# A change to a kernel

A Trainium2 kernel in raw Bass. Each change is traced through the code before it is run; then its result is given, and at the end why.

## The inputs

From the reference program:

~~~python
kernel_name = 'mk_xattn_ffn_d2_seqx_r8_f35d84'
~~~

The reference program's inputs, by name, type and shape:

~~~text
x: float32 [32, 128, 128]
ctx_1024: float32 [32, 77, 128]
L0_xattn_Wq: float32 [128, 128]
L0_xattn_bq: float32 [128]
L0_xattn_Wk: float32 [128, 128]
L0_xattn_bk: float32 [128]
L0_xattn_Wv: float32 [128, 128]
L0_xattn_bv: float32 [128]
L0_xattn_Wo: float32 [128, 128]
L0_xattn_bo: float32 [128]
L0_ffn_Wg: float32 [128, 16]
L0_ffn_w1: float32 [16, 128, 512]
L0_ffn_w2: float32 [16, 512, 128]
L1_ffn_W_up: float32 [512, 128]
L1_ffn_W_down: float32 [128, 512]
L1_ffn_W_q: float32 [512, 128]
L1_ffn_keys: float32 [4, 64, 2, 64]
L1_ffn_down_embed: float32 [512, 128]
L1_ffn_up_embed: float32 [512, 128]
~~~

## The kernel

This version passes the check below. Parts that the changes do not touch are left out, as marked.

~~~python
from contextlib import ExitStack
import numpy as np
import concourse.bass as bass
from concourse import mybir
F32 = mybir.dt.float32
BF16 = mybir.dt.bfloat16
U32 = mybir.dt.uint32
ALU = mybir.AluOpType
ACT = mybir.ActivationFunctionType
AXX = mybir.AxisListType.X
P = 128
D = 128
NT = 32
# ... lines 14 to 19 left out
DH = D // HEADS_A
KJ = TK // HEADS_A
KA = KJ * HEADS_A
NE = 16
CAP = NT * P // NE
F = 512
FC = F // P
NBUF = 4
HP = 4
NK = 64
TOP = 8
PE_N = 512
XI = PE_N // NK
LATE = 4
SUMS = TOP + (TOP - 1) * LATE
DENSE = XI * NK
WIDE = DENSE + SUMS
# ... lines 37 to 42 stand in the diff
class Steps:
    def __init__(self, eng, sem):
        self.eng, self.sem, self.n = eng, sem, 0
    def turn(self):
        self.eng.sem_clear(self.sem)
        self.n = 0
    def mark(self, ins):
        ins.then_inc(self.sem, 1)
        self.n += 1
        return self.n
    def need(self, n):
        self.eng.wait_ge(self.sem, n)
    def __call__(self, ins):
        self.need(self.mark(ins))
def program(nc, a):
    with ExitStack() as ctx:
        def sb(name, shape, dt=F32):
# ... lines 60 to 62 left out
        banks = ctx.enter_context(nc.psum_tensor("banks", [P, 8 * 512], F32))
        bank = [banks[:, n * 512:(n + 1) * 512] for n in range(8)]
        two = range(2)
# ... lines 66 to 70 left out
        before = sb("before", [P, P], BF16)
# ... lines 72 to 81 left out
        pp = [arena[:, 2 + p, 0:HP * WIDE].rearrange("p (h w) -> p h w", h=HP) for p in two]
# ... lines 83 to 100 left out
        w_down_t = sb("w_down_t", [P, FC, D])
        down_t = sb("down_t", [P, PE_N])
# ... lines 103 to 105 left out
        z1 = sb("z1", [P, 2 * HP * NK])
# ... lines 107 to 149 left out
        first = [sb(f"first{p}", [P, HP, 3 * TOP]) for p in two]
        sim_y = [sb(f"sim_y{p}", [P, HP - 1, NK]) for p in two]
        picked_all = sb("picked", [P, 2, HP * WIDE])
        picked = [picked_all[:, p, :].rearrange("p (h w) -> p h w", h=HP) for p in two]
        made_x = picked_all[:, :, :].rearrange("p o w -> p (o w)")[:, 0:NT * D].rearrange("p (n d) -> p n d", n=NT)
        xt = [sb(f"xt{p}", [P, P]) for p in two]
        h1 = [sb(f"h1{p}", [P, FC, P]) for p in two]
# ... lines 157 to 185 left out
        (down_mm, xt3_mm, xt3_ready, cxh_ready, sim_mm, sim_ready, score_mm, up_mm, h1_ready, near_ready, vv_ready,
         best_ready, own_ready, bexp_ready, norm_ready, pp_ready, picked_ready, weighed, silu_ready, tail_ready, wt_mm,
         out_mm, x4_ready) = map(sem, (
            "down_mm xt3_mm xt3_ready cxh_ready sim_mm sim_ready score_mm up_mm h1_ready near_ready vv_ready "
            "best_ready own_ready bexp_ready norm_ready pp_ready picked_ready weighed silu_ready tail_ready wt_mm "
            "out_mm x4_ready").split())
        xt_in = [sem(f"xt_in{p}") for p in two]
        wt_ready = [sem(f"wt_ready{p}") for p in two]
# ... lines 194 to 197 left out
        def results(p):
            return bank[4 * p + 3][:, P:P + D]
        def top_y(p):
            return sims(p)[:, 0][:, :, 0:TOP]
        def most(p):
# ... lines 203 to 207 left out
        FIRST = 0
# ... lines 209 to 221 left out
        def _(sp):
            begin(sp, (*x_in, *xe_in, *y_out, *xt_in), 16)
            def load_blocks(i):
                for p in two:
                    sp.wait_ge(x_in[p], 16 + 32 * i)
                    sp.dma_start(x_all[:, bass.ds(i * TT + p * BT, BT), :],
                                 x_rows[:, bass.ds(i * TT + p * BT, BT), :]).then_inc(x_in[p], 16)
                    sp.dma_start(ctx_t[:, bass.ds(i * TT + p * BT, BT), :],
# ... lines 230 to 232 left out
            sp.dma_start(wq1[:, :, :], a["w_q"].rearrange("(c q) d -> q c d", q=P)).then_inc(wts_z, 16)
            sp.dma_start(keys1[:, :, :], a["keys"]).then_inc(wts_z, 16)
            for b in range(NBUF):
                load_expert(sp, b, b)
            sp.dma_start(ctx_nat[:, :, :], a["ctx"].rearrange("b k d -> k b d")).then_inc(ctx_in, 16)
            for t, src in ((w_up_t[:, :], a["w_up_t"]), (w_down_t[:, :, :], a["w_down_t"].rearrange("(c i) d -> i c d", c=FC)),
                           (down_t[:, :], a["down_t"]), (up_e[:, :, :], a["up_e"].rearrange("(c i) d -> i c d", c=FC))):
                sp.dma_start(t, src).then_inc(wts_d, 16)
            with sp.Fori(2, NI) as i:
                load_blocks(i)
            for n in two:
                for p in two:
                    sp.wait_ge(scattered[n][p], 16 * BT * (NI // 2))
            def load_slots(i, b):
                sp.wait_ge(xe_in[b], 16 + 16 * i)
                sp.dma_start(xe[b][:, :, :],
                             a["slots"][bass.ds(i * NBUF * CAP + b * CAP, CAP), :].rearrange("(s p) d -> p s d", p=P)
                             ).then_inc(xe_in[b], 16)
            def experts(i, more):
                for b in range(NBUF):
                    if more:
                        sp.wait_ge(xet_mm, 1 + NBUF * i + b + 1)
                        load_slots(i + 1, b)
                    sp.wait_ge(y_ready, 1 + NBUF * i + b + 1)
                    sp.dma_start(a["made"][bass.ds(i * NBUF * CAP + b * CAP, CAP), :].rearrange("(s p) d -> p s d", p=P),
                                 ye[b % 2][:, :, :]).then_inc(y_out[b % 2], 16)
                    if more:
                        load_expert(sp, i * NBUF + NBUF + b, b)
            for b in range(NBUF):
                load_slots(0, b)
            with sp.Fori(0, NE // NBUF - 1) as i:
                experts(i, True)
# ... lines 265 to 271 stand in the diff
            def store_d(i):
                for p in two:
                    sp.wait_ge(x4_ready, 1 + 2 * i + p + 1)
# ... lines 275 to 281 stand in the diff
                load_d(i)
                store_d(i - 2)
            store_d(NT // 2 - 2)
            store_d(NT // 2 - 1)
            for p in two:
                sp.wait_ge(stored[p], 16 * (NT // 2))
        @block.gpsimd
        def _(pool):
            step = Steps(pool, pool_steps)
            step(pool.memset(ident[:, :], 0.0))
            step(pool.affine_select(out=ident[:, :], in_=ident[:, :], compare_op=ALU.not_equal, fill=1.0, base=0,
                                    pattern=[[-1, P]], channel_multiplier=1))
            hm = head_mask[:, :].rearrange("p (j h) -> p j h", j=KJ)
            step(pool.memset(head_mask[:, :], 1.0))
            step(pool.affine_select(out=hm, in_=hm, compare_op=ALU.is_ge, fill=0.0, base=0,
                                    pattern=[[0, KJ], [-DH, HEADS_A]], channel_multiplier=1))
            step(pool.affine_select(out=hm, in_=hm, compare_op=ALU.is_ge, fill=0.0, base=DH - 1,
# ... lines 299 to 315 left out
            def roots1(i):
# ... lines 317 to 321 left out
                step(pool.tensor_tensor(nb[:, :], mv[:, :, 0], rstd[:, :], ALU.mult))
                pool.tensor_scalar(nb[:, :], nb[:, :], -1.0, None, ALU.mult).then_inc(rstd1_ready, 1)
            def roots2(i):
# ... lines 325 to 329 left out
                step(pool.tensor_tensor(nb2[:, :], mv2[:, :, 0], rstd2[:, :], ALU.mult))
                pool.tensor_scalar(nb2[:, :], nb2[:, :], -1.0, None, ALU.mult).then_inc(rstd2_ready, 1)
# ... lines 332 to 338 left out
            def rows(i):
                tiles = slice(i * TT, i * TT + TT)
# ... lines 341 to 343 left out
                step(pool.tensor_scalar(row_f[:, :], e_less[:, :], float(CAP), float(NE * CAP), ALU.mult, ALU.add))
                step(pool.tensor_tensor(gather_row[:, tiles], row_f[:, :], loc[:, :], ALU.add))
                step(pool.tensor_tensor(row_f[:, :], gather_row[:, tiles], dump_row[:, tiles], ALU.subtract))
                step(pool.tensor_tensor(row_f[:, :], row_f[:, :], valid[:, :], ALU.mult))
# ... lines 348 to 381 left out
            def biases3(g):
# ... lines 383 to 386 left out
                step(pool.tensor_tensor(cnb[p][:, :], cmv3[p][:, :, 0], crstd[p][:, :], ALU.mult))
                pool.tensor_scalar(cnb[p][:, :], cnb[p][:, :], -1.0, None, ALU.mult).then_inc(crstd3_ready, 1)
            for p in two:
                pool.wait_ge(y_out[p], 16 + 16 * (NE // 2))
            hold(pool, made_row_ready, 1)
            gathers(0)
            gathers(1)
            gathers(2)
            gathers(3)
            for g in range(NB):
                biases3(g)
                if g + 4 < NB:
                    gathers(g + 4)
            def sums(i, p):
                pool.wait_ge(near_ready, 2 * i + p + 1)
                pool.tensor_tensor(vv[p][:, 0:HP - 1, 0:DENSE].rearrange("p h (i j) -> p h i j", i=XI),
# ... lines 403 to 419 stand in the diff
            for h in LAST_HEADS:
                pool.tensor_tensor(pp[1][:, h, :], pp[1][:, h, :], picked[1][:, h, :], ALU.mult).then_inc(weighed, 1)
        @block.scalar
        def _(act):
            begin(act, (*wt_ready, xet_ready, h1_ready))
            for t, name in ((wk_t, "wk_t"), (wv_t, "wv_t")):
                act.dma_start(t[:, :], a[name]).then_inc(wts_kv, 16)
            for t, src in ((bk[:, :], a["bk"].rearrange("(e o) -> e o", o=1)), (bv[:, :], a["bv"].rearrange("(e o) -> e o", o=1))):
                act.dma_start(t, src).then_inc(wts_kv, 16)
            for t, src in ((wq[:, :], a["wq"]), (wo_t[:, :], a["wo_t"]), (bq[:, :], a["bq"].rearrange("(e o) -> e o", o=1)),
                           (wg[:, :], a["wg"]),
                           (bo_rows[:, :], a["bo"].rearrange("(o e) -> o e", o=1).broadcast_to([KA, D]))):
                act.dma_start(t, src).then_inc(wts_a, 16)
            def copy(done, dst, src):
                act.activation(dst, src, ACT.Copy).then_inc(done, 1)
            def normalise(first, dst, scale, bias, done):
                for t in range(BT):
                    ins = act.activation(dst[:, t, :], x_all[:, first + t, :], ACT.Identity,
# ... lines 438 to 454 left out
            def exps(i, p):
                act.wait_ge(shift_ready, 2 * i + p + 1)
                act.activation(attn[p][:, :, :], attn[p][:, :, :], ACT.Exp, scale=DH ** -0.5).then_inc(exp_ready, 1)
# ... lines 458 to 472 left out
            def choice_exps(i):
                act.wait_ge(lshift_ready, i + 1)
                act.activation(lexp[:, :, :], lexp[:, :, :], ACT.Exp).then_inc(lexp_ready, 1)
            def turn(i, j, more):
                exps(i, 0)
                if j is not None:
                    slot_rows(j, 1)
                probabilities_out(i, 0)
                exps(i, 1)
                probabilities_out(i, 1)
                attended_out(i, 0)
                if more:
                    normalised(i + 1, 0)
                    normalised(i + 1, 1)
                attended_out(i, 1)
                if j is not None:
                    choice_exps(j)
                if more:
                    keys_out(i + 1, 0)
                    tokens_out(i + 1, 0)
                    keys_out(i + 1, 1)
                slot_rows(i, 0)
                if more:
                    tokens_out(i + 1, 1)
# ... lines 497 to 502 left out
            for i in range(NI):
                turn(i, i - 1 if i else None, i + 1 < NI)
# ... lines 505 to 509 left out
            with act.Fori(0, NE // NBUF) as i:
# ... lines 511 to 531 left out
            def roots2(g):
# ... lines 533 to 537 left out
                act.activation(cscale[p][:, :], cve2[p][:, :], ACT.Exp, scale=-0.5).then_inc(crstd2_ready, 1)
            def roots3(g):
# ... lines 540 to 544 left out
                act.activation(crstd[p][:, :], cve3[p][:, :], ACT.Exp, scale=-0.5).then_inc(croot3_ready, 1)
            def exps(g):
                p = g % 2
                act.wait_ge(crstd2_ready, g + 1)
                act.wait_ge(cbias_ready, g + 1)
                if g >= 2:
                    act.wait_ge(x3_ready, g - 1)
                for t in range(BT):
                    ins = act.activation(sc[p][:, t, :], sc[p][:, t, :], ACT.Exp, bias=cbias[p][:, t:t + 1],
                                         scale=cscale[p][:, t:t + 1], accum_out=csum[p][:, t:t + 1])
                ins.then_inc(cexp_ready, 1)
# ... lines 556 to 572 left out
            exps(0)
# ... lines 574 to 576 left out
            exps(1)
            tokens_out(2)
            probabilities_out(1)
            for g in range(NB - 2):
                roots3(g)
                roots2(g + 2)
                last_tokens(g)
                exps(g + 2)
                if g + 3 < NB:
                    tokens_out(g + 3)
                last_tokens_out(g)
                probabilities_out(g + 2)
            roots3(NB - 2)
            last_tokens(NB - 2)
            last_tokens_out(NB - 2)
            def similarities(i, p):
                act.wait_ge(sim_mm, 2 * i + p + 1)
                if i is not FIRST:
                    act.wait_ge(vv_ready, 2 * i - 2 + p + 1)
                act.activation(first[p][:, :, TOP:2 * TOP], sims(p)[:, 0, :, NK - XI:NK], ACT.Copy)
# ... lines 597 to 602 stand in the diff
                for p in two:
                    act.wait_ge(best_ready, 1 + 2 * i + p + 1)
                    act.activation(bexp[p][:, :, :], best[p][:, :, :], ACT.Exp).then_inc(bexp_ready, 1)
            def exps(i, p):
                act.wait_ge(best_ready, 1 + 2 * i + p + 1)
                if i is not FIRST:
                    act.wait_ge(wt_mm, 2 * i - 2 + p + 1)
                act.wait_ge(vv_ready, 2 * i + p + 1)
                act.wait_ge(own_ready, 2 * i + p + 1)
# ... lines 612 to 634 stand in the diff
                silus(i, 0)
# ... lines 636 to 655 stand in the diff
        @block.tensor
        def _(pe):
            begin(pe, (xet_mm, h_mm, y_mm, up_mm))
            pe.wait_ge(consts, 1)
            def tile(i, p, t):
                return x_all[:, i * TT + p * BT + t, :]
            def keys_values(i, p):
                blk = slice(i * TT + p * BT, i * TT + p * BT + BT)
                pe.wait_ge(x_in[p], 16 + 32 * i + 32)
                if i:
                    pe.wait_ge(u_ready, 2 * (i - 1) + p + 1)
                kv = bank[p][:, :].rearrange("p (v b k) -> p v b k", v=2, b=BT)
                pe.matmul(kv[:, 0], wk_t[:, :], ctx_t[:, blk, 0:KA], start=True, stop=True)
                pe.matmul(kv[:, 1], wv_t[:, :], ctx_t[:, blk, 0:KA], start=True, stop=True).then_inc(kv_mm, 1)
            def projected_keys(i, p):
                pe.wait_ge(km_ready, 2 * i + p + 1)
                pe.wait_ge(vm_ready, 2 * i + p + 1)
# ... lines 673 to 686 left out
            def scores(i, p):
                pe.wait_ge(xnt_ready, 2 * i + p + 1)
                pe.wait_ge(g_ready, 2 * i + p + 1)
                pe.wait_ge(wg_ready, 1)
                pe.matmul(bank[2 + p][:, 0:BT * KA], bq_rows[:, :], km[p][:, :, :].rearrange("p b k -> p (b k)"),
                          start=True, stop=False)
                for t in range(BT):
                    ins = pe.matmul(bank[2 + p][:, t * KA:(t + 1) * KA], xn_t[p][:, t, :], gk[p][:, t, :],
                                    start=False, stop=t == BT - 1)
                ins.then_inc(sc_mm, 1)
# ... lines 697 to 725 left out
            def places(i):
# ... lines 727 to 729 left out
                for t in range(TT - 1):
                    left = TT - 1 - t
                    pe.matmul(o[:, (t + 1) * NE:].rearrange("p (b e) -> p b e", b=left), ones_bf[:, :],
                              onehot[:, t:t + 1, :].broadcast_to([P, left, NE]), start=False, stop=False)
                if i:
                    pe.wait_ge(carry_ready, i)
                pe.matmul(o.rearrange("p (b e) -> p b e", b=TT), ones_bf[:, :],
                          carry[:, :].unsqueeze(1).broadcast_to([P, TT, NE]), start=False, stop=True).then_inc(loc_mm, 1)
# ... lines 738 to 747 left out
            def turn(i, j, more):
                scores(i, 0)
                if j is not None:
                    places(j)
                values(i, 0)
                scores(i, 1)
                probabilities_t(i, 0)
                values(i, 1)
                attention(i, 0)
                if more:
                    keys_values(i + 1, 0)
                probabilities_t(i, 1)
                attended_t(i, 0)
                if more:
                    keys_values(i + 1, 1)
                attention(i, 1)
                if more:
                    projected_keys(i + 1, 0)
                logits(i, 0)
                attended_t(i, 1)
                if more:
                    projected_keys(i + 1, 1)
                    tokens_t(i + 1, 0)
                logits(i, 1)
                if more:
                    tokens_t(i + 1, 1)
            for i in range(NI):
                turn(i, i - 1 if i else None, i + 1 < NI)
# ... lines 776 to 779 left out
            for s in two:
                for h in range(HP):
                    c, lo = s * 2 + h // 2, (h % 2) * NK
                    ins = pe.matmul(bank[1 + 4 * (h % 2)][:, c * NK:(c + 1) * NK], wq1[lo:lo + NK, c, :],
                                    keys1[lo:lo + NK, c, :], start=True, stop=True, skip_group_check=True)
# ... lines 785 to 791 left out
            with pe.Fori(0, NE // NBUF) as i:
# ... lines 793 to 798 left out
                def hidden(b):
                    pe.wait_ge(w_in[b], 32 * i + 32)
                    pe.wait_ge(xet_ready, 1 + NBUF * i + b + 1)
                    for c in range(FC):
                        ins = pe.matmul(bank[2 + 2 * (b % 2) + c // 2][:, (c % 2) * CAP:(c % 2 + 1) * CAP],
                                        w1[b][:, c * P:(c + 1) * P], xe_t[b % 2][:, :], start=True, stop=True)
                    ins.then_inc(h_mm, 1)
# ... lines 806 to 816 left out
                hidden(0)
                hidden(1)
                for b in range(2, NBUF):
                    slots_t(b)
                    make(b - 2)
                    hidden(b)
# ... lines 823 to 835 left out
            def scores(g):
                p = g % 2
                pe.wait_ge(cxnt_ready, g + 1)
                if g >= 2:
                    pe.wait_ge(cmax_ready, g - 1)
                for t in range(BT):
                    ins = pe.matmul(bank[4 * p + 1][:, t * TK:(t + 1) * TK], xn_t[p][:, t, :], ctx_t[:, g * BT + t, :],
                                    start=True, stop=True)
                ins.then_inc(csc_mm, 1)
# ... lines 845 to 866 left out
                    ins = pe.transpose(bank[4 * p + 3][:, t * P:(t + 1) * P], xh[p][:, t, :], ident[:, :])
                ins.then_inc(xt3_mm, 1)
            tokens_t(0)
            scores(0)
            tokens_t(1)
            probabilities_t(0)
            scores(1)
            for g in range(NB - 1):
                attention(g)
                if g:
                    last_tokens_t(g - 1)
                if g + 2 < NB:
                    tokens_t(g + 2)
                probabilities_t(g + 1)
                if g + 2 < NB:
                    scores(g + 2)
# ... lines 883 to 905 stand in the diff
                    pe.wait_ge(x4_ready, 1 + 2 * i - 2 + p + 1)
# ... lines 907 to 913 stand in the diff
                    pe.wait_ge(h1_ready, 1 + 2 * j + 2 + p + 1)
                for c in range(FC):
                    for h in range(HP):
                        n = P - 1 if c == FC - 1 and h > 0 else P
                        ins = pe.matmul(bank[4 * p][0:n, c * P:(c + 1) * P], pp[p][:, h, c * P:c * P + n], ident[:, :],
                                        is_transpose=True, start=h == 0, stop=h == HP - 1)
                ins.then_inc(wt_mm, 1)
            def add_experts(j, p, more=True):
                pe.wait_ge(wt_ready[p], 1 + j + 1)
                if more:
                    pe.wait_ge(picked_ready, 1 + 2 * j + 2 + p + 1)
# ... lines 925 to 959 stand in the diff
                for c in range(FC):
                    if h == 0 and c == FC - 1:
                        pe.wait_ge(tail_ready, NT)
                    rows = P - 1 if c == FC - 1 and h > 0 else P
                    ins = pe.matmul(bank[4][0:rows, c * P:(c + 1) * P], pp[1][:, h, c * P:c * P + rows], ident[:, :],
                                    is_transpose=True, start=False, stop=n == HP - 1, skip_group_check=True)
            ins.then_inc(wt_mm, 1)
            for p in two:
                add_experts(NT // 2 - 1, p, more=False)
        @block.vector
        def _(dve):
            begin(dve, (y_ready, x4_ready, best_ready, picked_ready))
            step = Steps(dve, dve_steps)
            def own_tile(i, p, t):
                return x_all[:, i * TT + p * BT + t, :]
            def own_statistics(i, p, bn, mv, done):
# ... lines 976 to 986 left out
            def keys_values(i, p):
# ... lines 988 to 992 left out
                for v, (dst, bias, done) in enumerate(((km, bk, km_ready), (vm, bv, vm_ready))):
                    dve.scalar_tensor_tensor(out=dst[p][:, :, :], in0=kv[:, v], scalar=bias[:, 0:1],
                                             in1=head_mask[:, :].unsqueeze(1).broadcast_to([P, BT, KA]),
                                             op0=ALU.add, op1=ALU.mult).then_inc(done, 1)
            def values(i, p):
# ... lines 998 to 1000 left out
                dve.scalar_tensor_tensor(out=uv[p][:, :, :], in0=bo_rows[:, :].unsqueeze(1).broadcast_to([KA, BT, D]),
                                         scalar=1.0 / HEADS_A,
                                         in1=bank[p][0:KA, :].rearrange("p (b d) -> p b d", b=BT),
                                         op0=ALU.mult, op1=ALU.add).then_inc(u_ready, 1)
            def shift(i, p):
# ... lines 1006 to 1011 left out
                dve.tensor_tensor(attn[p][:, :, :].rearrange("p b (j h) -> p b j h", j=KJ), s,
                                  m.unsqueeze(2).broadcast_to([P, BT, KJ, HEADS_A]), ALU.subtract).then_inc(shift_ready, 1)
            def divide(i, p):
# ... lines 1015 to 1019 left out
                dve.tensor_tensor(s, s, m.unsqueeze(2).broadcast_to([P, BT, KJ, HEADS_A]), ALU.mult).then_inc(attn_ready, 1)
# ... lines 1021 to 1029 left out
            def choices(i):
                lg = bank[7][:, 0:TT * NE].rearrange("p (b e) -> p b e", b=TT)
                numbers = expert_less[:, :].unsqueeze(1).broadcast_to([P, TT, NE])
# ... lines 1033 to 1037 left out
                step(dve.tensor_tensor(logit[:, :, :], lg, lmax[:, :].unsqueeze(2).broadcast_to([P, TT, NE]), ALU.subtract))
                step(dve.scalar_tensor_tensor(out=place[:, :, :], in0=logit[:, :, :], scalar=0.0, in1=numbers,
                                              op0=ALU.is_ge, op1=ALU.mult))
                step(dve.tensor_reduce(e_less[:, :], place[:, :, :], AXX, ALU.min))
                dve.tensor_tensor(onehot[:, :, :], numbers, e_less[:, :].unsqueeze(2).broadcast_to([P, TT, NE]),
                                  ALU.is_equal).then_inc(oh_ready, 1)
            def choice_shift(i):
# ... lines 1045 to 1047 left out
                dve.tensor_tensor(lexp[:, :, :], logit[:, :, :], rstd2[:, :].unsqueeze(2).broadcast_to([P, TT, NE]),
                                  ALU.mult).then_inc(lshift_ready, 1)
            def locations(i):
# ... lines 1051 to 1054 left out
                dve.tensor_tensor(place[:, :, :], onehot[:, :, :],
                                  bank[7][:, 256:256 + TT * NE].rearrange("p (b e) -> p b e", b=TT),
                                  ALU.mult).then_inc(loc_read, 1)
                dve.wait_ge(loc_read, i + 1)
                dve.tensor_reduce(loc[:, :], place[:, :, :], AXX, ALU.add).then_inc(loc_ready, 1)
            def gates(i):
# ... lines 1061 to 1064 left out
                step(dve.tensor_tensor(gate[:, i * TT:i * TT + TT], lsum[:, :], valid[:, :], ALU.mult))
            def turn(i, j, more):
                shift(i, 0)
                if j is not None:
                    locations(j)
                divide(i, 0)
                values(i, 0)
                shift(i, 1)
                if more:
                    statistics1(i + 1, 0)
                divide(i, 1)
                add_attention(i, 0)
                values(i, 1)
                statistics2(i, 0)
                if more:
                    keys_values(i + 1, 0)
                add_attention(i, 1)
                if more:
                    keys_values(i + 1, 1)
                statistics2(i, 1)
                if i + 2 < NI:
                    statistics1(i + 2, 1)
                if j is not None:
                    gates(j)
                choices(i)
                choice_shift(i)
            step.turn()
# ... lines 1092 to 1096 left out
            dve.tensor_copy(bq_rows[:, :], bq[:, :].broadcast_to([P, P])).then_inc(wg_ready, 1)
# ... lines 1098 to 1102 left out
            for i in range(NI):
                turn(i, i - 1 if i else None, i + 1 < NI)
            locations(NI - 1)
            dve.wait_ge(z_mm, 2 * HP)
            for r in two:
                put = z1[:, :].rearrange("p (c r k) -> p c r k", c=HP, r=2)[:, :, r]
# ... lines 1109 to 1113 left out
            with dve.Fori(0, NE // NBUF) as i:
# ... lines 1115 to 1133 left out
            def combine(g):
                dve.wait_ge(gathered[g], 16 * BT)
                for n in range(g * BT, g * BT + BT):
                    ins = dve.scalar_tensor_tensor(out=tile(n), in0=made_x[:, n, :], scalar=gate[:, n:n + 1],
                                                   in1=tile(n), op0=ALU.mult, op1=ALU.add)
# ... lines 1139 to 1157 left out
            def maximum(g):
# ... lines 1159 to 1162 left out
                step(dve.tensor_tensor(sc[p][:, :, :], bank[4 * p + 1][:, 0:BT * TK].rearrange("p (b k) -> p b k", b=BT),
                                       causal[:, :].unsqueeze(1).broadcast_to([P, BT, TK]), ALU.add))
                dve.tensor_reduce(cmax[p][:, :], sc[p][:, :, :], AXX, ALU.max, negate=True).then_inc(cmax_ready, 1)
            def biases(g):
# ... lines 1167 to 1169 left out
                dve.tensor_tensor(cbias[p][:, :], cmax[p][:, :], cscale[p][:, :], ALU.mult).then_inc(cbias_ready, 1)
# ... lines 1171 to 1174 left out
            def add_attention(g):
                p = g % 2
                dve.wait_ge(co_mm, g + 1)
                for t in range(BT):
                    n = g * BT + t
                    ins = dve.scalar_tensor_tensor(out=tile(n), in0=bank[4 * p + 3][:, t * D:(t + 1) * D],
                                                   scalar=csum[p][:, t:t + 1], in1=tile(n), op0=ALU.mult, op1=ALU.add)
                ins.then_inc(x3_ready, 1)
            step.turn()
# ... lines 1184 to 1205 left out
            def near_tops(i, p):
                hold(dve, sim_ready, 2 * i + p + 1)
                for h in range(HP):
                    ins = dve.max(first[p][:, h, 0:TOP], sims(p)[:, 0, h, 0:NK - XI])
                step(ins)
                for h in range(HP):
                    ins = dve.max(top_y(p)[:, h, :], sims(p)[:, 1, h, :])
                for h in range(HP):
                    ins = dve.max(first[p][:, h, 2 * TOP:3 * TOP], first[p][:, h, 0:2 * TOP])
                step(ins)
                step(dve.tensor_tensor(most(p), first[p][:, :, 2 * TOP], top_y(p)[:, :, 0], ALU.add))
                dve.tensor_tensor(near[p][:, :, :], first[p][:, :, :], most(p).unsqueeze(2).broadcast_to([P, HP, 3 * TOP]),
                                  ALU.subtract).then_inc(near_ready, 1)
            def own_sums(i, p):
                dve.wait_ge(near_ready, 2 * i + p + 1)
                dve.tensor_tensor(vv[p][:, HP - 1, 0:DENSE].rearrange("p (i j) -> p i j", i=XI),
                                  near[p][:, HP - 1, TOP:2 * TOP].unsqueeze(2).broadcast_to([P, XI, NK]),
                                  sims(p)[:, 1, HP - 1, :].unsqueeze(1).broadcast_to([P, XI, NK]),
                                  ALU.add).then_inc(own_ready, 1)
            def best_pairs(i, p):
                dve.wait_ge(near_ready, 2 * i + p + 1)
                top = top_y(p)
                dst = vv[p][:, :, DENSE:ROOM].rearrange("p h (s w) -> p h s w", s=2)
                firsts = near[p][:, :, :].rearrange("p h (s k) -> p h s k", s=3)[:, :, 0:3:2]
                dve.tensor_tensor(dst[:, :, :, 0:TOP], firsts[:, :, :, 0:1].broadcast_to([P, HP, 2, TOP]),
                                  top.unsqueeze(2).broadcast_to([P, HP, 2, TOP]), ALU.add)
                for s in two:
                    ins = dve.tensor_tensor(dst[:, :, s, TOP:SUMS].rearrange("p h (r c) -> p h r c", c=LATE),
                                            firsts[:, :, s, 1:TOP].unsqueeze(3).broadcast_to([P, HP, TOP - 1, LATE]),
                                            top[:, :, 0:LATE].unsqueeze(2).broadcast_to([P, HP, TOP - 1, LATE]), ALU.add)
                step(ins)
                for h in range(HP):
                    ins = dve.max(best[p][:, h, :], vv[p][:, h, WIDE:ROOM])
                ins.then_inc(best_ready, 1)
            def pick(i, p):
                dve.wait_ge(best_ready, 1 + 2 * i + p + 1)
                dve.wait_ge(vv_ready, 2 * i + p + 1)
                dve.wait_ge(own_ready, 2 * i + p + 1)
                dve.wait_ge(score_mm, 2 * i + p + 1)
                for h in range(HP):
                    ins = dve.scalar_tensor_tensor(out=picked[p][:, h, :], in0=vv[p][:, h, 0:WIDE],
                                                   scalar=best[p][:, h, TOP - 1:TOP], in1=scores_of(p),
                                                   op0=ALU.is_ge, op1=ALU.mult)
                ins.then_inc(picked_ready, 1)
            def norms(i, p):
                dve.wait_ge(bexp_ready, 2 * i + p + 1)
                step(dve.tensor_reduce(bsum[p][:, :], bexp[p][:, :, :], AXX, ALU.add))
                dve.reciprocal(bsum[p][:, :], bsum[p][:, :]).then_inc(norm_ready, 1)
            def tail(j, p, last=None):
                dve.wait_ge(silu_ready, 2 * j + p + 1 if last is None else NT + HP - 1)
                dve.tensor_reduce(pp[p][:, 0, PE_N - 1:PE_N], pp[p][:, :, PE_N - 1:WIDE], mybir.AxisListType.XY, ALU.add
                                  ).then_inc(tail_ready, 1)
            def result(j, p):
                dve.wait_ge(out_mm, 2 * j + p + 1)
                xs = x_all[:, bass.ds(2 * j + p, 1), :].rearrange("p o d -> p (o d)")
# ... lines 1261 to 1296 stand in the diff
            result(NT // 2 - 1, 1)
def kernel(**inputs):
    from concourse import bacc
    from concourse.bass_utils import run_bass_kernel_spmd
    i = {name: np.asarray(value) for name, value in inputs.items()}
    keys = i["L1_ffn_keys"].transpose(2, 0, 3, 1)
    keys = keys.reshape(2, HP // 2, 2 * NK, NK).reshape(HP, P, NK).transpose(1, 0, 2)
    arrays = {
        "x": i["x"], "ctx": i["ctx_1024"], "ctx_t": i["ctx_1024"].transpose(2, 0, 1),
        "wq": i["L0_xattn_Wq"], "wk_t": i["L0_xattn_Wk"].T, "wv_t": i["L0_xattn_Wv"].T, "wo_t": i["L0_xattn_Wo"].T,
        "bq": i["L0_xattn_bq"], "bk": i["L0_xattn_bk"], "bv": i["L0_xattn_bv"], "bo": i["L0_xattn_bo"],
        "wg": i["L0_ffn_Wg"], "w1": i["L0_ffn_w1"], "w2": i["L0_ffn_w2"],
        "w_up_t": i["L1_ffn_W_up"].T, "w_down_t": i["L1_ffn_W_down"].T, "w_q": i["L1_ffn_W_q"], "keys": keys,
        "down_t": i["L1_ffn_down_embed"].T, "up_e": i["L1_ffn_up_embed"],
    }
    arrays = {name: np.ascontiguousarray(value) for name, value in arrays.items()}
# ... lines 1313 to 1318 left out
    return run_bass_kernel_spmd(nc, [arrays], core_ids=[0]).results[0]["out"]
~~~

## The check

Each version is built for the chip and then run in the instruction-level simulator with its race detector on. The run must end, and the outputs must be finite and agree with the reference within bounds. A version can fail by a data race, a semaphore race, a deadlock, NaN or inf, wrong values, a read of memory that it has not written, or a refusal by the build. The simulator fills memory that was never written with NaN and refuses most reads of bytes that still belong to an earlier tile. The race detector takes semaphore waits and drains, with what follows from them, as order. Queue order serves between TensorE's matmuls and transposes, except in the row-tile case below; on another engine it does not order a compute instruction's write after an earlier compute instruction's read, whatever the distance. It also counts as data races, when nothing orders them, two engines on one PSUM bank and 32-partition quadrant, reads included; two matmuls from different row tiles of one tiling mode into one bank and quadrant; and two Pool instructions in which different Q7 cores both read or both write the same 16 partitions, the cores being counted from each operand's start partition. A wait on an engine's compute instruction covers its earlier compute instructions. Most reads of SBUF or PSUM bytes last written under another tensor's name are refused, padding included.

## Change 1, to the kernel above

~~~diff
--- before.py
+++ after.py
@@ -37,6 +37,7 @@
 ROOM = WIDE + SUMS
 HD = 1
 LAST_HEADS = (1, 2, 3, 0)
+HALVES = (slice(0, HP // 2), slice(HP // 2, HP))
 EPS = 1e-5
 MASKED = -1e30
 DUMP = NT * P
@@ -265,7 +266,8 @@
             experts(NE // NBUF - 1, False)
             def load_d(i):
                 for p in two:
-                    sp.wait_ge(up_mm, 1 + 2 * i)
+                    if i is not FIRST:
+                        sp.wait_ge(score_mm, 2 * i - 2 + p + 1)
                     sp.wait_ge(xt_in[p], 16 + 16 * i)
                     sp.dma_start(xt[p][:, :], x3_t[:, bass.ds(i * 2 + p, 1), :].rearrange("d o t -> d (o t)")
                                  ).then_inc(xt_in[p], 16)
@@ -275,7 +277,7 @@
                     sp.dma_start(out_rows[:, bass.ds(i * 2 + p, 1), :],
                                  x_all[:, bass.ds(i * 2 + p, 1), :]).then_inc(stored[p], 16)
             sp.wait_ge(xt3_ready, 1)
-            load_d(0)
+            load_d(FIRST)
             load_d(1)
             sp.wait_ge(xt3_ready, NB)
             with sp.Fori(2, NT // 2) as i:
@@ -403,17 +405,18 @@
                                    near[p][:, 0:HP - 1, TOP:2 * TOP].unsqueeze(3).broadcast_to([P, HP - 1, XI, NK]),
                                    sim_y[p][:, :, :].unsqueeze(2).broadcast_to([P, HP - 1, XI, NK]),
                                    ALU.add).then_inc(vv_ready, 1)
-            def weigh(i, p):
+            def weigh(i, p, heads=slice(0, HP)):
                 pool.wait_ge(pp_ready, 2 * i + p + 1)
                 pool.wait_ge(picked_ready, 1 + 2 * i + p + 1)
-                pool.tensor_tensor(pp[p][:, :, :], pp[p][:, :, :], picked[p][:, :, :], ALU.mult).then_inc(weighed, 1)
+                pool.tensor_tensor(pp[p][:, heads, :], pp[p][:, heads, :], picked[p][:, heads, :], ALU.mult).then_inc(weighed, 1)
+            sums(0, 0)
+            sums(0, 1)
             with pool.Fori(0, NT // 2 - 1) as i:
-                sums(i, 0)
-                sums(i, 1)
                 weigh(i, 0)
-                weigh(i, 1)
-            sums(NT // 2 - 1, 0)
-            sums(NT // 2 - 1, 1)
+                for heads in HALVES:
+                    weigh(i, 1, heads)
+                sums(i + 1, 0)
+                sums(i + 1, 1)
             weigh(NT // 2 - 1, 0)
             pool.wait_ge(pp_ready, NT)
             pool.wait_ge(picked_ready, 1 + NT)
@@ -597,6 +600,8 @@
                 copy(sim_ready, sim_y[p][:, :, :], sims(p)[:, 1, 0:HP - 1])
             def hidden(i, p):
                 act.wait_ge(up_mm, 1 + 2 * i + p + 1)
+                if i is not FIRST:
+                    act.wait_ge(down_mm, 2 * i - 2 + p + 1)
                 act.activation(h1[p][:, :, :], bank[4 * p][:, :].rearrange("p (c t) -> p c t", c=FC), ACT.Silu
                                ).then_inc(h1_ready, 1)
             def best_exps(i):
@@ -612,23 +617,21 @@
                 act.activation(pp[p][:, :, :], vv[p][:, :, 0:WIDE], ACT.Exp).then_inc(pp_ready, 1)
             def silus(i, p):
                 act.wait_ge(norm_ready, 2 * i + p + 1)
-                act.wait_ge(weighed, 2 * i + p + 1)
                 for h in range(HP):
+                    if h == 0 or p and h == HP // 2:
+                        act.wait_ge(weighed, 3 * i + p + 1 + (1 if h else 0))
                     ins = act.activation(pp[p][:, h, :], pp[p][:, h, :], ACT.Silu, scale=bsum[p][:, h:h + 1])
                 ins.then_inc(silu_ready, 1)
             def weights_out(i, p):
                 act.wait_ge(wt_mm, 2 * i + p + 1)
                 copy(wt_ready[p], w_t[p][:, :, :], bank[4 * p][:, :].rearrange("p (c t) -> p c t", c=FC))
-            def turn(i, j, more):
+            def turn(i, j, more, most=True):
                 if j is not None:
-                    silus(j, 1)
-                exps(i, 0)
+                    weights_out(j, 0)
                 best_exps(i)
                 if j is not None:
-                    weights_out(j, 0)
                     weights_out(j, 1)
                 if more:
-                    similarities(i + 1, 0)
                     similarities(i + 1, 1)
                 exps(i, 1)
                 act.preload_act_table(ACT.Silu)
@@ -636,20 +639,29 @@
                 if more:
                     hidden(i + 1, 0)
                     hidden(i + 1, 1)
-            similarities(0, 0)
-            similarities(0, 1)
+                    silus(i, 1)
+                    act.preload_act_table(ACT.Exp)
+                    exps(i + 1, 0)
+                    if most:
+                        similarities(i + 2, 0)
+            similarities(FIRST, 0)
+            similarities(FIRST, 1)
             roots3(NB - 1)
             last_tokens(NB - 1)
             last_tokens_out(NB - 1)
-            hidden(0, 0)
-            hidden(0, 1)
+            hidden(FIRST, 0)
+            hidden(FIRST, 1)
+            act.preload_act_table(ACT.Exp)
+            exps(FIRST, 0)
+            similarities(1, 0)
             turn(0, None, True)
-            with act.Fori(1, NT // 2 - 1) as i:
+            with act.Fori(1, NT // 2 - 2) as i:
                 turn(i, i - 1, True)
+            turn(NT // 2 - 2, NT // 2 - 3, True, most=False)
             turn(NT // 2 - 1, NT // 2 - 2, False)
             act.wait_ge(norm_ready, NT)
             for n, h in enumerate(LAST_HEADS):
-                act.wait_ge(weighed, NT + n)
+                act.wait_ge(weighed, 3 * (NT // 2 - 1) + 2 + n)
                 act.activation(pp[1][:, h, :], pp[1][:, h, :], ACT.Silu, scale=bsum[1][:, h:h + 1]).then_inc(silu_ready, 1)
             weights_out(NT // 2 - 1, 0)
             weights_out(NT // 2 - 1, 1)
@@ -883,23 +895,30 @@
             attention(NB - 1)
             last_tokens_t(NB - 2)
             pe.wait_ge(wts_d, 64)
-            def keys(i):
-                for p in two:
-                    pe.wait_ge(xt_in[p], 32 + 16 * i)
-                    pe.wait_ge(best_ready, 1 + 2 * i - 2 + p + 1 if i is not FIRST else 1)
-                    pe.matmul(bank[4 * p + 1][:, :], xt[p][:, :], z1[:, :], start=True, stop=True).then_inc(sim_mm, 1)
-            def up(i, p):
-                pe.wait_ge(h1_ready, 1 + 2 * i - 2 + p + 1 if i is not FIRST else 1)
+            def keys(i, p):
+                pe.wait_ge(xt_in[p], 32 + 16 * i)
+                if i is not FIRST:
+                    pe.wait_ge(best_ready, 1 + 2 * i - 2 + p + 1)
+                    pe.wait_ge(own_ready, 2 * i - 2 + p + 1)
+                pe.matmul(bank[4 * p + 1][:, :], xt[p][:, :], z1[:, :], start=True, stop=True).then_inc(sim_mm, 1)
+            def up(i, p, j=None):
+                if j is not None:
+                    pe.wait_ge(wt_ready[p], 1 + j + 1)
                 for c in range(FC):
                     ins = pe.matmul(bank[4 * p][:, c * P:(c + 1) * P], w_up_t[:, c * P:(c + 1) * P], xt[p][:, :],
                                     start=True, stop=True)
                 ins.then_inc(up_mm, 1)
             def scores(i, p):
-                pe.wait_ge(picked_ready, 1 + 2 * i - 2 + p + 1 if i is not FIRST else 1)
-                pe.matmul(bank[4 * p + 2][:, :], xt[p][:, :], down_t[:, :], start=True, stop=True)
+                if i is not FIRST:
+                    pe.wait_ge(picked_ready, 1 + 2 * i - 2 + p + 1)
+                ins = pe.matmul(bank[4 * p + 2][:, :], xt[p][:, :], down_t[:, :], start=True, stop=True)
+                if i is not FIRST:
+                    ins.then_inc(score_mm, 1)
             def last_scores(p, first=False):
-                pe.matmul(bank[4 * p + 3][:, 0:SUMS], xt[p][:, :], down_t[:, PE_N - 1:PE_N].broadcast_to([P, SUMS]),
-                          start=first, stop=True, skip_group_check=True).then_inc(score_mm, 1)
+                ins = pe.matmul(bank[4 * p + 3][:, 0:SUMS], xt[p][:, :], down_t[:, PE_N - 1:PE_N].broadcast_to([P, SUMS]),
+                                start=first, stop=True, skip_group_check=True)
+                if first:
+                    ins.then_inc(score_mm, 1)
             def down(i, p):
                 pe.wait_ge(h1_ready, 1 + 2 * i + p + 1)
                 if i is not FIRST:
@@ -907,7 +926,8 @@
                 else:
                     pe.wait_ge(picked_ready, 1 + p + 1)
                 for c in range(FC):
-                    pe.matmul(results(p), h1[p][:, c, :], w_down_t[:, c, :], start=c == 0, stop=False)
+                    ins = pe.matmul(results(p), h1[p][:, c, :], w_down_t[:, c, :], start=c == 0, stop=False)
+                ins.then_inc(down_mm, 1)
             def back(j, p, more=True):
                 pe.wait_ge(tail_ready, 2 * j + p + 1)
                 if more:
@@ -925,35 +945,45 @@
                 for c in range(FC):
                     ins = pe.matmul(results(p), w_t[p][:, c, :], up_e[:, c, :], start=False, stop=c == FC - 1)
                 ins.then_inc(out_mm, 1)
-            def turn(i, j, more):
-                if j is not None:
-                    back(j, 0)
-                    back(j, 1)
-                if more:
-                    keys(i + 1)
+            def turn(i, j, more, most=True):
+                if more:
+                    up(i + 1, 0, j)
                 if j is not None:
                     add_experts(j, 0)
                     add_experts(j, 1)
+                if more:
+                    up(i + 1, 1, j)
                 for p in two:
                     down(i, p)
                     if more:
-                        scores(i + 1, p)
                         last_scores(p)
-                        up(i + 1, p)
+                if more:
+                    scores(i + 1, 0)
+                    scores(i + 1, 1)
+                back(i, 0, more)
+                if more:
+                    if most:
+                        keys(i + 2, 0)
+                    back(i, 1)
+                    if most:
+                        keys(i + 2, 1)
             pe.wait_ge(cmax_ready, NB)
-            keys(FIRST)
+            keys(FIRST, 0)
+            keys(FIRST, 1)
             for p in two:
                 scores(FIRST, p)
             last_tokens_t(NB - 1)
             pe.wait_ge(xt3_ready, NB)
             for p in two:
+                up(FIRST, p)
                 last_scores(p, first=True)
-                up(FIRST, p)
+            keys(1, 0)
+            keys(1, 1)
             turn(FIRST, None, True)
-            with pe.Fori(1, NT // 2 - 1) as i:
+            with pe.Fori(1, NT // 2 - 2) as i:
                 turn(i, i - 1, True)
+            turn(NT // 2 - 2, NT // 2 - 3, True, most=False)
             turn(NT // 2 - 1, NT // 2 - 2, False)
-            back(NT // 2 - 1, 0, more=False)
             pe.wait_ge(cleared, 1)
             for n, h in enumerate(LAST_HEADS):
                 pe.wait_ge(silu_ready, NT + n)
@@ -1261,36 +1291,37 @@
                 dve.tensor_tensor(xs, xs, results(p), ALU.add).then_inc(x4_ready, 1)
             def turn(i, j, more):
                 step.turn()
-                best_pairs(i, 1)
-                if j is not None:
-                    tail(j, 1)
-                pick(i, 0)
+                if more:
+                    near_tops(i + 1, 0)
                 norms(i, 0)
-                pick(i, 1)
                 if j is not None:
                     result(j, 0)
                 norms(i, 1)
                 if j is not None:
                     result(j, 1)
                 if more:
-                    near_tops(i + 1, 0)
-                    own_sums(i + 1, 0)
+                    near_tops(i + 1, 1)
                     best_pairs(i + 1, 0)
                 tail(i, 0)
                 if more:
-                    near_tops(i + 1, 1)
+                    own_sums(i + 1, 0)
+                    best_pairs(i + 1, 1)
                     own_sums(i + 1, 1)
+                    tail(i, 1)
+                    pick(i + 1, 0)
+                    pick(i + 1, 1)
             step.turn()
-            near_tops(0, 0)
-            own_sums(0, 0)
-            best_pairs(0, 0)
-            near_tops(0, 1)
-            own_sums(0, 1)
+            for p in two:
+                near_tops(FIRST, p)
+                best_pairs(FIRST, p)
+                own_sums(FIRST, p)
+            pick(FIRST, 0)
+            pick(FIRST, 1)
             turn(0, None, True)
             with dve.Fori(1, NT // 2 - 1) as i:
                 turn(i, i - 1, True)
             turn(NT // 2 - 1, NT // 2 - 2, False)
-            dve.wait_ge(h1_ready, 1 + NT)
+            dve.wait_ge(wt_ready[1], NT // 2)
             dve.memset(bank[4][:, :], 0.0).then_inc(cleared, 1)
             tail(NT // 2 - 1, 1, last=True)
             result(NT // 2 - 1, 0)
~~~

### Trace

1. The hunks in diff order.
- `HALVES` adds two slices of heads.
- SP `load_d`: the guard of `xt[p]` moves from `up_mm` to `score_mm`.
- Pool: `weigh` takes heads, `weighed` rises by 3 per step, and `sums` moves a step ahead.
- ACT: `hidden` waits on `down_mm`; `silus` uses 3-per-step counts; `turn` is reordered, with `exps(i+1, 0)` and `similarities(i+2, 0)` pulled forward.
- PE: `keys` takes p and waits on `own_ready`; `up` waits on `wt_ready[p]` only if `j` is given; `score_mm` moves to `scores`; `down` increments `down_mm`; `turn` and the prologue are reordered. Banks 4p to 4p+3 are involved.
- DVE: `turn` and the prologue are reordered; the final memset of bank 4 waits on `wt_ready[1]`.

2. `weighed` counts. Each of the 15 loop trips (i = 0..14) gives 3, total 45. `weigh(15, 0)` makes 46, then the four last heads 47..50. `silus(15, 0)` waits for 3*15+1 = 46. `silus(i, 1)` waits for 3i+2 at h=0 and 3i+3 at h=2; for i=0 these are 2 and 3, the two halves. The final ACT loop waits for 47+n. All agree.

3. ACT order counts. `exps` runs (0,0), turn 0: (0,1), (1,0), and so on to turn 14: (14,1), (15,0), turn 15: (15,1). So `pp_ready` 2i+p+1 is right. `similarities` runs (0,0), (0,1), (1,0), turn 0: (1,1), (2,0); turn 13 issues (15,0), turn 14 with `most=False` issues (15,1). Right. PE `keys` issues (0,·), (1,·), then (i+2,·) through turn 13, so `sim_mm` reaches 32.

4. `xt[p]`. Is it overwritten while still read? `load_d(i)` waits `score_mm` 2i-2+p+1. For i=1 that is p+1, from `last_scores(p, first=True)`, issued after `keys`, `scores` and `up` of step 0. For i=2 it is 3 or 4, from `scores(1, p)` in PE turn 0, after `up(1, ·)`, `last_scores` and `keys(1, ·)`. Matmuls complete in order, as the Trainium skill's TensorE page states, so the wait covers all four readers. Closed.

5. Bank 4p+1. `keys(i, p)` waits for `best_ready` and `own_ready` of step i-1. DVE reads of `sims(p)` and `top_y(p)` end there, and the ACT reads precede through `sim_ready`. The body of `most(p)` is left out. Closed on the printed reads.

6. Bank 4p+3. `pick(i, p)` reads columns 0:36 (SUMS = 8+28) through `scores_of`, whose body is left out. `last_scores(p)` comes after `down(i, p)`, whose first matmul has `start=c == 0`. By the PSUM page of the Trainium skill this clears the bits of the bank, so `start=False` overwrites. `add_experts(j, p)` waits `picked_ready` 1+2j+2+p+1, which is `pick(j+1, p)`, now at the end of DVE turn j. `down(i, p)` waits `x4_ready` of step i-1, and `result(i-1, p)` sits after `pick(i, ·)` on DVE. No collision.

7. Bank 4p+2. `scores(i, p)` waits `picked_ready` of step i-1 for i > 0, so the read by `pick` is over. `pick(1, p)` waits `score_mm` p+3, incremented by `scores(1, p)`, after both `last_scores`. Closed.

8. Bank 4p, middle trip i=5. PE turn 4 runs `up(5, p)`, then `back(4, p)`, which waits `h1_ready` 1+10+p+1, i.e. `hidden(5, p)` has read. PE turn 5 runs `up(6, p, 4)` with `pe.wait_ge(wt_ready[p], 1 + j + 1)` = 6, which is `weights_out(4, p)`. Ordered.

9. Bank 4p, first trip. PE runs `up(FIRST, 0)`, `last_scores`, `up(FIRST, 1)`, `last_scores`, `keys(1, 0)`, `keys(1, 1)`, then `turn(FIRST, None, True)`, whose first line is `up(i + 1, 0, j)` with `j = None`. The new body is `if j is not None: pe.wait_ge(wt_ready[p], ...)`, so `up(1, 0)` waits for nothing. It writes `bank[4 * p][:, c * P:(c + 1) * P]`, all of bank 0. The reader of `up(FIRST, 0)`'s output is `hidden(FIRST, 0)` on ACT: `act.activation(h1[p]..., bank[4 * p][:, :]...)`. The removed line in `up` was `pe.wait_ge(h1_ready, 1 + 2 * i - 2 + p + 1 ...)`, which at i=1, p=0 is 2, exactly that read.

10. Does an earlier PE wait imply `hidden(FIRST, 0)`? The candidates are those of `keys(1, p)`.
- `xt_in[p]` 48: SP loads after `score_mm` p+1, a PE increment; no ACT read is involved.
- `best_ready` 2+p and `own_ready` p+1: DVE runs `near_tops`, `best_pairs`, `own_sums` for step 0. Their printed ACT dependency is `sim_ready`, 1 and 2, raised by `similarities(FIRST, ·)`, which ACT issues before `hidden(FIRST, 0)`.
- `xt3_ready` NB comes from `last_tokens_out(NB - 1)`, also before `hidden` on ACT, and PE waits for it before `up(FIRST, ·)`.
None covers `hidden(FIRST, 0)`. The first `h1_ready` wait on PE is in `down(FIRST, 0)`, after `up(1, 0)`. The same holds for `up(1, 1)` in bank 4: it is issued before `down`, and `add_experts` is skipped with `j` None. So a PE write and an ACT read of the same bank and quadrants are unordered.

11. Consequence. If ACT is late, `h1` takes step 1's values. Timing may let ACT finish first, since a DMA of about 2 µs sits between, but that is not order for the detector. The PSUM page of the Trainium skill asks for a semaphore guard per bank and quadrant.

12. Remaining places, hang first. In turn i, DVE `tail(i, 0)` needs `silus(i, 0)`, which needs `exps(i, 1)` and `weighed` 3i+1; Pool's `weigh(i, 0)` needs `exps(i, 0)` and `pick(i, 0)`, both in the previous turn. `exps(i+1, 0)` needs `back(i, 0)`, whose needs are `tail(i, 0)` and `hidden(i+1, 0)`, both earlier on their engines. `keys(i+2, 0)` needs `own_sums(i+1, 0)`, before `tail(i, 1)`. `pick(i+1, p)` needs `sums(i+1, p)` on Pool, after `weigh(i, 1)`. No cycle.

13. SBUF reuse. `vv[0]` is rewritten by `best_pairs(i+1, 0)` after `norms(i, 0)`, whose `bexp_ready` follows `exps(i, 0)` on ACT. `vv[1]` is rewritten by `best_pairs(i+1, 1)` after `tail(i, 0)`, whose `silu_ready` follows `exps(i, 1)`. `h1[p]` is protected by `down_mm` 2i-2+p+1. `picked[p]` is protected by `vv_ready` of the next step, after `weigh` on Pool. The tail memset of bank 4 waits `wt_ready[1]` 16 = 1+14+1, `weights_out(14, 1)`. All close.

14. Weighing. Counts, steady-state guards and progress hold. The one fault found is in the first turn: with `j = None`, `up(1, 0)` overwrites bank 0 with no order after `hidden(FIRST, 0)`, and `up(1, 1)` does the same to bank 4. It is absent from the order on every schedule, so the race detector should report a data race between TensorE and ScalarE on PSUM early in the last phase, before any wrong value is compared.

Verdict before the run: it fails with a data race (chance of passing: 6 in 100).

### Result

The version failed with a data race.

~~~text
PsumBankConflict: PSUM bank conflict (core 0): PE WRITE(banks) and the earlier Activation READ(banks) both use PSUM bank 0, partitions 0-31, and nothing orders them: the earlier instruction is Activation instruction #279 and engine PE is only synchronized with Activation instructions through #278.
Prior Instruction I-1415 : ACT Activation wait:S[up_mm]>=2 out=[dt.float32@h10_sb_set:[[512, 128], [1, 512]]] in=[dt.float32@banks_set:[[4096, 128], [1, 512]], 0, 1, 0] func=ActivationFunctionType.Silu  update:S[h1_ready]++1
Current Instruction I-2487 :  PE Matmult out=[dt.float32@banks_set:[[4096, 128], [1, 128]]] in=[dt.float32@xt0_sb_set:[[128, 128], [1, 128]], dt.float32@w_up_t_sb_set:[[512, 128], [1, 128]]] start_tensor_calc=True stop_tensor_calc=True tile_size=(128, 128) tile_position=(0, 0) 
~~~

## Trying a fix

Steps 9 and 10 found this. The PE `Matmult` I-2487 is `up(1, 0)`, called with `j = None`. The Activation I-1415, #279, is `hidden(FIRST, 0)`, reading bank 0 after `up_mm` 2. PE is ordered only through #278. `up(1, 1)` repeats the slip in bank 4.

~~~diff
--- before.py
+++ after.py
@@ -905,4 +905,6 @@
                 if j is not None:
                     pe.wait_ge(wt_ready[p], 1 + j + 1)
+                elif i is not FIRST:
+                    pe.wait_ge(h1_ready, 1 + 2 * i - 2 + p + 1)
                 for c in range(FC):
                     ins = pe.matmul(bank[4 * p][:, c * P:(c + 1) * P], w_up_t[:, c * P:(c + 1) * P], xt[p][:, :],
~~~

At i=1 the new waits ask `h1_ready` for 2 and 3, the increments of `hidden(FIRST, 0)` and `hidden(FIRST, 1)`. Both need only `up(FIRST, p)`, issued earlier on PE, so no cycle arises. Calls for `FIRST` skip the wait; later calls keep `wt_ready`, whose ACT copy follows `hidden`. The remaining risk is a second fault behind the first, likely in a left-out body such as `most(p)`; the recounted orders close elsewhere. Chance of passing: 84 in 100.

The patched version passed the check.

The pass confirms that the missing first-turn order was the fault, and shows no second one behind it in the simulator; the patched version was not run on a chip. The patch cures the race: `up(1, p)` now comes after `hidden(FIRST, p)`. As `up(1, 1)` stands ahead of `down(FIRST, 0)` in the PE queue, its wait also holds `down(FIRST, 0)` until `hidden(FIRST, 1)` is done, which the race did not ask for. The value 3 for bank 4 was not tested alone. "Both need only `up(FIRST, p)`" is too narrow: ACT first issues `last_tokens_out(NB - 1)`, whose PE work is also earlier.

## Why change 1 failed

The deciding rule is that two engines on one PSUM bank and quadrant need an order between them. It is in the check's description and on the PSUM page of the Trainium skill, which reports error 1004 and wrong read data on overlap, so a chip is exposed too. Before the change, the `h1_ready` wait in `down(i, p)`, which stood ahead of `up(i + 1, p)`, already gave that order at each later step, and the wait in `up` asked for the same value. Whether the two accesses overlap on a chip was not run.

The trace in hindsight. Steps 9 and 10 decided it and hold: the missing wait at `j = None`, then the test that no earlier PE wait covers `hidden(FIRST, 0)`. The pass agrees, for the simulator, with the closures in steps 2 to 8, 12 and 13, but proves none of them alone. Step 5 left `most(p)` and step 6 left `scores_of` unseen; neither bears on the fault. The timing remark in step 11, that ACT may finish first, is an estimate that no run measured.

To carry over. When a software-pipelined loop swaps a buffer-reuse wait for one that exists only when a previous step is passed in, run the prologue and first turn by hand: for each buffer that is written again there, find the earlier accesses and the order, direct or through other engines, that covers them. In PSUM the accesses to look for include all those by another engine to the same bank and quadrant.
